# A change to a kernel

A Trainium2 kernel in raw Bass. Each change is traced through the code before it is run; then its result is given, and at the end why.

## The inputs

The reference program's inputs, by name, type and shape:

~~~text
x: float32 [16, 256, 128]
ctx_768: float32 [16, 64, 96]
mask_1x1xSxS2_bk0: bool [1, 1, 256, 64]
g_xattn: float32 [4]
g_ffn: float32 [4]
L0_xattn_Wq: float32 [128, 512]
L0_xattn_Wk: float32 [96, 512]
L0_xattn_Wv: float32 [96, 512]
L0_xattn_Wo: float32 [512, 128]
L0_xattn_bo: float32 [128]
L0_ffn_gate_w: float32 [8, 128]
L0_ffn_down_w: float32 [8, 64, 128]
L0_ffn_down_b: float32 [8, 64]
L0_ffn_up_w: float32 [8, 128, 64]
L0_ffn_up_b: float32 [8, 128]
L1_xattn_wq: float32 [128, 128]
L1_xattn_bq: float32 [128]
L1_xattn_wk: float32 [96, 128]
L1_xattn_bk: float32 [128]
L1_xattn_wv: float32 [96, 128]
L1_xattn_bv: float32 [128]
L1_xattn_wo: float32 [128, 128]
L1_xattn_bo: float32 [128]
L1_ffn_router_w: float32 [128, 8]
L1_ffn_router_b: float32 [8]
L1_ffn_we_gate: float32 [8, 128, 128]
L1_ffn_we_up: float32 [8, 128, 128]
L1_ffn_we_down: float32 [8, 128, 128]
L2_xattn_Wq: float32 [128, 1024]
L2_xattn_Wk: float32 [96, 1024]
L2_xattn_Wv: float32 [96, 1024]
L2_xattn_Wo: float32 [1024, 128]
L2_xattn_bo: float32 [128]
L2_ffn_gate_w: float32 [8, 128]
L2_ffn_gate_bias: float32 [8]
L2_ffn_w1: float32 [8, 128, 128]
L2_ffn_w3: float32 [8, 128, 128]
L2_ffn_w2: float32 [8, 128, 128]
L2_ffn_sw1: float32 [256, 128]
L2_ffn_sw3: float32 [256, 128]
L2_ffn_sw2: float32 [128, 256]
L3_xattn_ln_gamma: float32 [128]
L3_xattn_ln_beta: float32 [128]
L3_xattn_Wq: float32 [128, 1024]
L3_xattn_Wkv: float32 [96, 2048]
L3_xattn_Wo: float32 [1024, 128]
L3_xattn_bo: float32 [128]
L3_ffn_clip_x: float32 [1]
L3_ffn_clip_down: float32 [1]
L3_ffn_w_gate: float32 [352, 128]
L3_ffn_w_up: float32 [352, 128]
L3_ffn_w_down: float32 [128, 352]
~~~

## The kernel

This version passes the check below. Parts that the changes do not touch are left out, as marked.

~~~python
from contextlib import ExitStack
import concourse.bass as bass
from concourse import mybir
F32 = mybir.dt.float32
BF16 = mybir.dt.bfloat16
F32R = mybir.dt.float32r
U8 = mybir.dt.uint8
I32 = mybir.dt.int32
ALU = mybir.AluOpType
ACT = mybir.ActivationFunctionType
AX = mybir.AxisListType
ds = bass.ds
P = 128
BATCHES = 16
SEQ = 256
D = 128
KEYS = 64
DC = 96
TILES = BATCHES * SEQ // P
BANK = 512
GROUPS = TILES // 4
EPS = 1e-5
EXPERTS = 8
BN = 64
OPENING_BATCH = {12: -5, 13: -4, 14: -3}
MAGIC = 12582912.0
QMAX = 127.0
NEG = -1e30
BIG = 3e38
# ... lines 30 to 43 left out
ATTN = []
for _l, (_heads, _dh, _rows) in enumerate([(8, 64, DC), (16, 8, DC + 1), (16, 64, DC), (16, 64, DC)]):
    ATTN.append(Layer(_l, _heads, _dh, _rows, ATTN[:]))
FIRST, LAST = -5, 36
DRAIN = range(TILES - 2, TILES + 3)
OPENING = (-5, -4, -3)
OPENING_EXPERT = {0: -5, 2: -4, 4: -3}
class Signals:
    def __init__(self, sem):
# ... lines 53 to 58 left out
        self.f0_loaded = sem("f0_loaded")
# ... lines 60 to 62 left out
        self.consts_made = sem("consts_made")
# ... lines 64 to 114 left out
        self.f0_logits = sem("f0_logits")
        self.f0_exp = sem("f0_exp")
        self.f0_picks_T = sem("f0_picks_T")
        self.f0_gates_T = sem("f0_gates_T")
        self.f0_idx = sem("f0_idx")
        self.f0_T_evac = sem("f0_T_evac")
        self.f0_cols = sem("f0_cols")
        self.f0_cols_evac = sem("f0_cols_evac")
        self.table_warm = sem("table_warm")
        self.wd_made = sem("wd_made")
        self.wu_made = sem("wu_made")
        self.up0_done = sem("up0_done")
        self.act0_done = sem("act0_done")
        self.down0_done = sem("down0_done")
        self.x0_done = sem("x0_done")
        self.router_done = sem("router_done")
        self.router_evac = sem("router_evac")
        self.xnT_copied = sem("xnT_copied")
        self.w2_low = sem("w2_low")
# ... lines 134 to 169 left out
def opening(step):
    for t in OPENING:
        step(t, t % 4, t // 4)
def beside(step, t, between):
    step(t, t % 4, t // 4, between)
def steps(eng, step):
    for t in range(OPENING[-1] + 1, 4):
        step(t, t % 4, t // 4)
    with eng.Fori(1, 6) as i:
        for r in range(4):
            step(4 * i + r, r, i)
    for t in range(24, LAST):
        step(t, t % 4, t // 4)
def is_tile(n):
    return not isinstance(n, int) or 0 <= n < TILES
def is_pair(n):
    return not isinstance(n, int) or 0 <= n < BATCHES // 2
def is_batch(b):
    return not isinstance(b, int) or 0 <= b < BATCHES
def done(eng, sem, n):
    if not isinstance(n, int) or n >= 0:
        eng.wait_ge(sem, n + 1)
def link(eng, sm, count):
    def step_done(ins):
        count[0] += 1
        ins.then_inc(sm, 1)
        eng.wait_ge(sm, count[0])
    return step_done
def flamingo_program(nc, io):
    with ExitStack() as ctx:
        def sb(name, shape, dt=F32):
            return ctx.enter_context(nc.sbuf_tensor(name, shape, dt))
        def ps(name, shape, dt=F32):
            return ctx.enter_context(nc.psum_tensor(name, shape, dt))
        def sem(name):
            return ctx.enter_context(nc.semaphore(name))
        S = [ps("S0", [P, 1024]), ps("S1", [P, 1024])]
        PT = ps("PT", [P, 1024])
        GV = ps("GV", [P, BANK])
        OX = ps("OX", [P, BANK])
# ... lines 210 to 213 left out
        def wT_bank(c):
            return halves(S[1 - c // 2 % 2])[c % 2]
# ... lines 216 to 220 left out
        G = arena[:, 4096:8192].rearrange("p (n c) -> p n c", n=4)
        V = arena[:, 8192:10240].rearrange("p (n c) -> p n c", n=2)
# ... lines 223 to 229 left out
        M = sb("M", [P, 16, D])
        N = sb("N", [P, 16, D])
        ctx_b = sb("ctx_b", [P, 2, KEYS])
        ident = sb("ident", [P, P])
        ident_bf = sb("ident_bf", [P, P], BF16)
        ones = sb("ones", [P, P])
# ... lines 236 to 261 left out
        xT = sb("xT", [P, 2, P])
        stats2 = sb("stats2", [P, 4, 6])
        mv2 = sb("mv2", [P, 4, 2])
        rstd2 = sb("rstd2", [P, 4, 2])
        xn2 = sb("xn2", [P, 2, D])
        nmax = sb("nmax", [P, 2, 16])
        zsum = sb("zsum", [P, 2, 16])
        zinv = sb("zinv", [P, 2, 16])
        pT = sb("pT", [P, 2, 1024])
        wd_all = sb("wd_all", [P, EXPERTS * BN])
        wd_sel = arena[:, 2048:4096].rearrange("p (b c) -> p b c", b=BATCHES)
        wu_sel = arena[:, 8192:10240].rearrange("p (b d) -> p b d", b=BATCHES)
        h0 = arena[:, 7168:8192].rearrange("p (a t) -> p a t", a=4)
        db_in = sb("db_in", [8, BN])
        upb_in = sb("upb_in", [8, D])
        gwT = sb("gwT", [P, 2, 8])
        router_w = sb("router_w", [P, 8])
        router_b = sb("router_b", [P, 8])
        gbias = sb("gbias", [P, 8])
        pooled = sb("pooled", [P, BATCHES])
        picks0 = sb("picks0", [1, BATCHES, 2], I32)
# ... lines 283 to 286 left out
        ra = sb("ra", [P, TILES, 8])
# ... lines 288 to 321 left out
        row_scale = sb("row_scale", [P, D])
        magic = sb("magic", [P, 1])
        neg_magic = sb("neg_magic", [P, 1])
        moe1_flat = moe1[:, :, :, :].rearrange("p a e n -> p (a e n)")
        xq = moe1_flat[:, 0:2048].bitcast(BF16).rearrange("p (g t) -> p g t", g=GROUPS)
        y = moe1_flat[:, 2048:3072].rearrange("p (a q d) -> p a q d", a=2, q=4)
        silu3 = moe2_flat[:, 0:1536].rearrange("p (c t) -> p c t", c=3)
        hq = moe2_flat[:, 1536:3072].bitcast(BF16).rearrange("p (a c t) -> p a c t", a=2, c=3)
        s = Signals(sem)
        stored = [s.out_stored0, s.out_stored1]
        ffn_tiles = {1: 8, 2: 10}
        k0 = {1: 0, 2: GROUPS * 8}
        x_tok = io["x"].rearrange("b (h p) d -> p (b h) d", p=P)
        out_tok = io["out"].rearrange("b (h p) d -> p (b h) d", p=P)
        block = ctx.enter_context(nc.Block())
        @block.sync
        def _(sp):
            def load(dst, src, sm):
                sp.dma_start(dst, src).then_inc(sm, 16)
# ... lines 341 to 371 left out
            load(ln_g[:, :], io["L3_xattn_ln_gamma"].rearrange("(p a) -> p a", a=1), s.small_loaded)
            load(ln_b[:, :], io["L3_xattn_ln_beta"].rearrange("(p a) -> p a", a=1), s.small_loaded)
            load(bq_in[:, :], io["L1_xattn_bq"].rearrange("(p a) -> p a", a=1), s.small_loaded)
            load(wvT1[:, :], io["L1_v_T"], s.small_loaded)
            load(router_b[:, :], io["L1_ffn_router_b"].partition_broadcast(P), s.small_loaded)
            load(gbias[:, :], io["L2_ffn_gate_bias"].partition_broadcast(P), s.small_loaded)
            load(gwT[:, :, :].rearrange("p a e -> p (a e)"), io["gates_T"], s.small_loaded)
            load(mask_in[:, :, :], io["mask_1x1xSxS2_bk0"].rearrange("a b (h p) k -> p (a b h) k", p=P), s.small_loaded)
            sp.wait_ge(s.consts2, 4)
            load(wd_all[:, :], io["L0_down_T"], s.f0_loaded)
            for n in range(2):
                load(wu_all[BN * n:BN * n + BN, :], io["L0_up_T"], s.f0_loaded)
            load(upb_in[:, :], io["L0_ffn_up_b"], s.f0_loaded)
            load(db_in[:, :], io["L0_ffn_down_b"], s.f0_loaded)
            for n, w in enumerate(("we_gate", "we_up", "we_down")):
                load(moe1[:, n, :, :], io["L1_ffn_" + w].rearrange("e d f -> d e f"), s.f1_loaded)
            load(router_w[:, :], io["L1_ffn_router_w"], s.f1_loaded)
            for n, w in enumerate(("w1", "w3", "w2")):
                load(moe2_in[:, n, 0:8, :], io["L2_ffn_" + w].rearrange("e f d -> f e d"), s.f2_loaded)
# ... lines 391 to 404 left out
        W_LOADS = [64, 128, 192, 256]
        @block.gpsimd
        def _(pool):
            pool.memset(ident[:, :], 0.0).then_inc(s.consts_made, 1)
            pool.memset(ones[:, :], 1.0).then_inc(s.consts_made, 1)
            pool.memset(neg_half[:, :], -0.5).then_inc(s.consts_made, 1)
            pool.memset(eps[:, :], EPS).then_inc(s.consts_made, 1)
            pool.memset(magic[:, :], MAGIC).then_inc(s.consts_made, 1)
            pool.memset(neg_magic[:, :], -MAGIC).then_inc(s.consts_made, 1)
            pool.memset(hmask[:, :], 1.0).then_inc(s.consts_made, 1)
            pool.memset(q_in[:, :, :, :], 0.0).then_inc(s.consts_made, 1)
            pool.iota(rev[:, :], pattern=[[-1, 8]], base=8, channel_multiplier=0,
                      allow_small_or_imprecise_dtypes=True).then_inc(s.consts_made, 1)
            pool.wait_ge(s.consts_made, 9)
            pool.affine_select(out=ident[:, :], in_=ident[:, :], compare_op=ALU.not_equal, fill=1.0, base=0,
                               pattern=[[-1, P]], channel_multiplier=1).then_inc(s.consts2, 1)
            pool.affine_select(out=hmask[:, :], in_=hmask[:, :], compare_op=ALU.is_ge, fill=0.0, base=0,
                               pattern=[[-8, 16]], channel_multiplier=1).then_inc(s.consts2, 1)
            pool.wait_ge(s.consts2, 2)
            pool.tensor_copy(ident_bf[:, :], ident[:, :]).then_inc(s.consts2, 1)
            pool.affine_select(out=hmask[:, :], in_=hmask[:, :], compare_op=ALU.is_ge, fill=0.0, base=7,
                               pattern=[[8, 16]], channel_multiplier=-1).then_inc(s.consts2, 1)
            def attention(a):
                steps_of_layer = sum(TILES * (1 if b.l != 3 else 6) for b in ATTN[:a.l])
                per = 6 if a.l == 3 else 1
                def step(t, r, i, between=None):
                    T = a.tile0 + t
                    b = 2 * i + (r + 3) // 2
                    if r % 2 == 1 and is_batch(b):
                        par = ((r + 3) // 2) % 2
                        done(pool, s.v_done, a.fill0 + a.halves * (b - 2) + a.halves - 1)
                        pool.tensor_copy(ctx_b[0:DC + 1, par, :], ctxT[0:DC + 1, ds(b * KEYS, KEYS)]).then_inc(s.ctx_b_done, 1)
                    if a.l == 0 and isinstance(t, int) and t in (25, 27):
                        pool.wait_ge(s.small_loaded, SMALL)
# ... lines 439 to 442 left out
                    if is_tile(n):
                        j = r
                        done(pool, s.mv_done, a.tile0 + n)
                        pool.tensor_tensor(rstd[:, j, 0:1], mv[:, j, 1:2], eps[:, :], ALU.add).then_inc(s.rstd_step, 1)
                        pool.wait_ge(s.rstd_step, steps_of_layer + per * n + 1)
                        if a.l != 3:
                            pool.tensor_tensor(rstd[:, j, 1:2], rstd[:, j, 0:1], neg_half[:, :], ALU.pow).then_inc(s.rstd_done, 1)
                        else:
# ... lines 451 to 455 left out
                            pool.wait_ge(s.rstd_step, steps_of_layer + per * n + 4)
                            pool.tensor_tensor(rstd[:, j, 3:4], rstd[:, j, 3:4], eps[:, :], ALU.add).then_inc(s.rstd_step, 1)
                            pool.wait_ge(s.rstd_step, steps_of_layer + per * n + 5)
                            pool.tensor_tensor(rstd[:, j, 3:4], rstd[:, j, 3:4], neg_half[:, :], ALU.pow).then_inc(s.rstd_step, 1)
# ... lines 460 to 462 left out
                    if is_tile(n):
                        done(pool, s.mv2_done, a.tile0 + n)
                        pool.tensor_tensor(rstd2[:, q, 0:1], mv2[:, q, 1:2], eps[:, :], ALU.add).then_inc(s.rstd2_step, 1)
                        pool.wait_ge(s.rstd2_step, a.tile0 + n + 1)
                        pool.tensor_tensor(rstd2[:, q, 1:2], rstd2[:, q, 0:1], neg_half[:, :], ALU.pow).then_inc(s.rstd2_done, 1)
# ... lines 468 to 487 left out
            def split(high, low, src, sm, n):
                pool.tensor_copy(high, src).then_inc(sm, 1)
                pool.wait_ge(sm, n + 1)
                pool.tensor_tensor(low, src, high.bitcast(F32), ALU.subtract).then_inc(sm, 1)
            def split_tokens(l, g, par):
                split(xh[:, par, :].rearrange("p a t -> p (a t)"), xl[:, par, :].rearrange("p a t -> p (a t)"),
                      xnT[:, ds(g * BANK, BANK)], s.x_split, 2 * (GROUPS * (l - 1) + g))
            def moe_splits(l):
                E, K0 = ffn_tiles[l], k0[l]
                pool.wait_ge(s.xnT_copied, TILES * l)
                for g in range(2):
                    split_tokens(l, g, slice(g, g + 1))
                with pool.Fori(2, GROUPS) as g:
                    pool.wait_ge(s.gu_done, E * g + (K0 - E))
                    split_tokens(l, g, ds(g % 2, 1))
            pool.wait_ge(s.consts2, 4)
            pool.wait_ge(s.ctxT_evac, 2)
            step = attention(ATTN[0])
            opening(step)
            steps(pool, step)
            pool.wait_ge(s.g_done, ATTN[1].gfill0)
            pool.wait_ge(s.attn_w_loaded, W_LOADS[1])
            pool.tensor_copy(wq1, wq_in[:, 0:P]).then_inc(s.wq1_copied, 1)
            pool.wait_ge(s.out_done, TILES)
            pool.wait_ge(s.f0_loaded, F0)
            pool.wait_ge(s.f0_idx, 1)
            picked = [pool.alloc_register(f"down_pick{n}") for n in range(4)]
            for b in range(0, BATCHES, 2):
                pool.load(picked, picks0[0:1, b:b + 2, :].rearrange("p b k -> p (b k)"))
                for n in range(4):
                    e = pool.snap(picked[n], min_val=0, max_val=EXPERTS - 1)
                    ins = pool.tensor_copy(wd_sel[:, b + n // 2, BN * (n % 2):BN * (n % 2) + BN], wd_all[:, ds(e * BN, BN)])
                    if n % 2:
                        ins.then_inc(s.wd_made, 1)
            pool.wait_ge(s.m_evac, ATTN[2].mn0)
            pool.wait_ge(s.mn_done, ATTN[2].mn0)
            step = attention(ATTN[1])
            opening(step)
            steps(pool, step)
            moe_splits(1)
            qround = link(pool, s.q_round, [0])
            pool.wait_ge(s.q_step, Q3["inverses"])
            for n in range(9):
# ... lines 531 to 543 left out
            def over_partitions(n):
                pool.wait_ge(s.amax_done, n + 1)
                pool.partition_all_reduce(gmax[:, n:n + 1], amax1[:, n:n + 1], P, bass.bass_isa.ReduceOp.max).then_inc(s.gmax_done, 1)
            over_partitions(0)
            for g in range(2, GROUPS):
# ... lines 549 to 552 left out
            def add_y(g, r):
                done(pool, s.y_mul, g)
                pool.tensor_tensor(x[:, ds(4 * g, 4), :], y[:, r, :, :], x[:, ds(4 * g, 4), :], ALU.add).then_inc(s.y_done, 1)
            for r in range(2):
                add_y(r, r)
# ... lines 558 to 561 left out
        def _(act):
# ... lines 563 to 565 left out
            def gates():
                act.wait_ge(s.gates_loaded, GATES)
                act.activation(tg[:, :], gates_in[:, :], ACT.Tanh).then_inc(s.tg_made, 1)
                act.activation(sig[:, :], clip_in[:, :], ACT.Exp, scale=-1.0).then_inc(s.sig_exp, 1)
                act.wait_ge(s.tg_made, 1)
            def prep(a, between=None):
                K = a.K
# ... lines 573 to 586 left out
            def keys1(q):
                act.wait_ge(s.kT_done, q + 1)
                act.activation(kT[:, BANK * q:BANK * q + BANK], S[0][:, BANK * q:BANK * q + BANK], ACT.Copy).then_inc(s.m_evac, 1)
            def values1(q):
                a1 = ATTN[1]
                act.wait_ge(s.mn_done, a1.mn0 + q + 1)
                by_parity = N[0:a1.K, 8 * q:8 * q + 8, :].rearrange("p (c e) d -> p e c d", e=2)
                for e in range(2):
                    ins = act.activation(by_parity[:, e, :, :], n1_banks[q][e][0:a1.K, :].rearrange("p (c d) -> p c d", d=D),
                                         ACT.Identity, scale=tg[0:a1.K, 1:2])
                ins.then_inc(s.n_evac, 1)
            def attention(a):
                routed, rt0 = a.l in (1, 2), TILES * (a.l - 1)
                def step(t, r, i, between=None):
                    if a.l == 0 and isinstance(t, int):
                        if t in (32, 33):
# ... lines 603 to 622 left out
                    if is_tile(n):
                        done(act, s.xT2_done, a.tile0 + n)
                        dst = xn2T[:, (r + 1) % 2, :] if routed else xnT[:, ds(n * P, P)]
                        act.activation(dst, OX[:, P:2 * P], ACT.Copy, accum_out=token_sum[:, ds(n, 1)] if a.l == 0 else None).then_inc(s.xT2_evac, 1)
                    if routed and is_tile(t - 4):
                        done(act, s.router_done, rt0 + t - 4)
                        act.activation(lg[:, ds(t - 4, 1), :].rearrange("p a e -> p (a e)"), OX[:, 3 * P:3 * P + 8],
                                       ACT.Copy).then_inc(s.router_evac, 1)
                    def filled(k):
# ... lines 632 to 645 left out
                        if k == 0:
                            done(act, s.out_done, a.tile0 + 2 * b - 3)
                        act.activation(V[:, ((r + 2) // 2) % 2, BANK * k:BANK * k + BANK], GV[:, :], ACT.Copy).then_inc(s.v_evac, 1)
                    if a.halves == 2:
                        filled(0)
# ... lines 651 to 657 left out
                    if a.small and is_tile(t + 3):
                        done(act, s.q1_done, t + 3)
                        done(act, s.scores_done, a.tile0 + t + 1)
                        act.activation(qT[:, (r + 3) % 2, :], GV[:, 0:P], ACT.Identity, scale=a.scale, bias=bq_scaled[:, :]).then_inc(s.q1_evac, 1)
                    if between:
                        between()
                    filled(a.halves - 1)
                    if routed and is_tile(t - 3):
                        act.wait_ge(s.xT2_evac, a.tile0 + t - 2)
                        act.activation(xnT[:, ds((t - 3) * P, P)], xn2T[:, (r + 1) % 2, :], ACT.Copy).then_inc(s.xnT_copied, 1)
                return step
            prep(ATTN[0], gates)
# ... lines 670 to 682 left out
            def gelu(b):
                done(act, s.up0_done, b)
                done(act, s.down0_done, b - 4)
                act.activation(h0[:, b % 4, :], S[b // 2 % 2][:, BANK * (b % 2):BANK * (b % 2) + SEQ], ACT.Gelu,
                               bias=w0col[:, 1, b:b + 1]).then_inc(s.act0_done, 1)
# ... lines 688 to 695 left out
                def one(k, e):
                    done(act, s.gu_done, k)
                    done(act, s.hid_done, k - 2)
                    act.activation(silu[:, e % 2, :], S[0][:, BANK * (e % 2):BANK * (e % 2) + BANK], ACT.Silu).then_inc(s.silu_done, 1)
# ... lines 700 to 712 left out
            def second_exp():
                act.wait_ge(s.route_step, ROUTE["exp1_ready"])
                act.activation(r2[:, :], r1[:, :], ACT.Exp).then_inc(s.route_exp, 1)
# ... lines 716 to 736 left out
            def gate3(g):
                act.activation(xnT[:, ds(g * BANK, BANK)], xnT[:, ds(g * BANK, BANK)], ACT.Identity,
                               scale=sx[:, 1:2], bias=magic[:, :]).then_inc(s.x_scaled, 1)
            def integers_x(g):
                if isinstance(g, int) and g < 2:
                    act.wait_ge(s.x01_clamped, g + 1)
                else:
                    done(act, s.xq_clamped, g - 2)
                act.activation(xq[:, ds(g, 1), :].rearrange("p a t -> p (a t)"), xnT[:, ds(g * BANK, BANK)], ACT.Identity,
                               bias=neg_magic[:, :]).then_inc(s.xq_made, 1)
            def silu_of(g, c):
                done(act, s.gu3_done, 3 * g + c)
                done(act, s.h3_done, 3 * (g - 1) + c)
                src = S[0][:, BANK * c:BANK * c + BANK] if c < 2 else PT[:, 0:BANK]
                act.activation(silu3[:, c, :], src, ACT.Silu, scale=gscale[:, c:c + 1]).then_inc(s.silu3_done, 1)
            def group3(g):
                for c in range(3):
                    silu_of(g, c)
                if not isinstance(g, int) or g + 3 < GROUPS:
                    gate3(g + 3)
                if not isinstance(g, int) or g + 2 < GROUPS:
                    integers_x(g + 2)
# ... lines 759 to 768 left out
            def scale_h2(g):
                hv = hid3[:, 2, g * BANK:(g + 1) * BANK]
                act.activation(hv, hv, ACT.Identity, scale=sx[:, 3:4], bias=magic[:, :]).then_inc(s.h2_scaled, 1)
            def integers_h(g):
                done(act, s.h_scaled, g)
                done(act, s.h2_scaled, g)
                done(act, s.down3_done, g - 2)
                act.activation(hq[:, g % 2, :, :], hid3[:, :, g * BANK:(g + 1) * BANK], ACT.Identity, bias=neg_magic[:, :]).then_inc(s.hq_made, 1)
# ... lines 777 to 783 left out
        def _(dve):
            dve.memset(ctxT[DC:P, :], 1.0).then_inc(s.ctx_ones, 1)
            def prep(a):
                if a.l:
                    dve.wait_ge(s.add_row_made, 2 * a.l)
                dve.tensor_scalar(add_row[:, :], bo_in[:, a.l, :], tg[:, a.l:a.l + 1], 1.0 if a.small else 1.0 / a.H, ALU.mult, ALU.mult).then_inc(s.add_row_made, 1)
                dve.wait_ge(s.add_row_made, 2 * a.l + 1)
                row = N[DC:DC + 1, 0:a.H, :]
                bias = add_row[DC:DC + 1, :].unsqueeze(1).to_broadcast([1, a.H, D])
                if a.small:
                    dve.wait_ge(s.n_evac, a.mn0 + a.H // 8)
                    dve.tensor_tensor(row[:, 0, :], row[:, 0, :], add_row[DC:DC + 1, :], ALU.add).then_inc(s.add_row_made, 1)
                else:
                    dve.tensor_copy(row, bias).then_inc(s.add_row_made, 1)
            def attention(a):
                H = a.H
                W = H * KEYS
                def tokens(n):
                    return x[:, ds(n, 1), :].rearrange("p a d -> p (a d)")
                def step(t, r, i, between=None):
                    if is_tile(t - 1):
                        T, xt = a.tile0 + t - 1, tokens(t - 1)
                        dve.wait_ge(s.out_done, T + 1)
                        if a.l == 3:
                            dve.scalar_tensor_tensor(out=xt, in0=OX[:, 2 * P:3 * P], scalar=mask_row[:, (r + 1) % 2:(r + 1) % 2 + 1], in1=xt,
                                                     op0=ALU.add, op1=ALU.add).then_inc(s.x_done, 1)
                        else:
                            dve.tensor_tensor(xt, OX[:, 2 * P:3 * P], xt, ALU.add).then_inc(s.x_done, 1)
                    if is_tile(t + 4):
                        dve.bn_stats(stats[:, r, :], tokens(t + 4)).then_inc(s.stats_done, 1)
# ... lines 814 to 821 left out
                    if a.l == 3 and is_tile(t - 3):
                        dve.wait_ge(s.xn2_done, a.tile0 + t - 2)
                        dve.tensor_reduce(amax_x[:, ds(t - 3, 1)], xn2[:, (r + 1) % 2, :], AX.X, ALU.max,
                                          apply_absolute_value=True).then_inc(s.amax_x_done, 1)
                    if is_tile(t - 1):
                        dve.bn_stats(stats2[:, (r + 3) % 4, :], xt).then_inc(s.stats2_done, 1)
# ... lines 828 to 832 left out
                    if is_tile(n):
                        T, p, j = a.tile0 + n, r % 2, (r + 2) % 4
                        sc = S[p][:, 0:W].rearrange("p (h k) -> p h k", h=H)
                        dve.wait_ge(s.scores_done, T + 1)
                        dve.tensor_reduce(nmax[:, p, 0:H], sc, AX.X, ALU.max, negate=True).then_inc(s.max_done, 1)
                    if is_tile(t + 4):
                        dve.bn_aggr(mv[:, r, :], stats[:, r, :]).then_inc(s.mv_done, 1)
                    if is_tile(t - 1):
                        dve.bn_aggr(mv2[:, (r + 3) % 4, :], stats2[:, (r + 3) % 4, :]).then_inc(s.mv2_done, 1)
                    if is_tile(n):
                        dve.wait_ge(s.max_done, T + 1)
                        done(dve, s.turned, a.half0 + a.halves * (n - 4) + a.halves - 1)
                        dve.tensor_tensor(probs[:, j, 0:W].rearrange("p (h k) -> p h k", h=H), sc,
                                          nmax[:, p, 0:H].unsqueeze(2).to_broadcast([P, H, KEYS]), ALU.add).then_inc(s.sub_done, 1)
                    n = t + 1
                    if is_tile(n):
                        T, p, j = a.tile0 + n, (r + 1) % 2, (r + 1) % 4
                        dve.wait_ge(s.exp_done, T + 1)
                        dve.tensor_reduce(zsum[:, p, 0:H], probs[:, j, 0:W].rearrange("p (h k) -> p h k", h=H), AX.X,
                                          ALU.add).then_inc(s.sum_done, 1)
                        dve.wait_ge(s.sum_done, T + 1)
                        done(dve, s.probs_done, T - 2)
# ... lines 855 to 858 left out
                    if is_tile(n):
                        T = a.tile0 + n
# ... lines 861 to 881 left out
            def at(name):
                assert ROUTE[name] == route_count[0], (name, route_count[0])
# ... lines 884 to 889 left out
            dve.wait_ge(s.small_loaded, SMALL)
            dve.tensor_scalar(bq_scaled[:, :], bq_in[:, :], ATTN[1].scale, None, ALU.mult).then_inc(s.bq_made, 1)
            mstep = link(dve, s.mask_made, [0])
            mstep(dve.tensor_copy(mask_f[:, :, :], mask_in[:, :, :]))
# ... lines 894 to 909 left out
            at("exp0_ready")
            route(dve.scalar_tensor_tensor(out=A0, in0=E0, scalar=0.0, in1=rv, op0=ALU.is_equal, op1=ALU.mult))
            route(dve.tensor_reduce(T12[:, 0:1], A0, AX.X, ALU.max))
            route(dve.tensor_scalar(one, A0, T12[:, 0:1], None, ALU.is_equal))
            route(dve.scalar_tensor_tensor(out=B0, in0=one, scalar=-BIG, in1=E0, op0=ALU.mult, op1=ALU.add))
            route(dve.tensor_reduce(second, B0, AX.X, ALU.max))
            at("second0_ready")
            route(dve.scalar_tensor_tensor(out=A0, in0=B0, scalar=second, in1=rv, op0=ALU.is_equal, op1=ALU.mult))
            route(dve.tensor_reduce(T12[:, 1:2], A0, AX.X, ALU.max))
            at("picked0")
            route(dve.tensor_scalar(two, A0, T12[:, 1:2], None, ALU.is_equal))
            dve.wait_ge(s.f0_exp, 2)
            route(dve.scalar_tensor_tensor(out=total, in0=total, scalar=1e-8, in1=e2, op0=ALU.mult, op1=ALU.add))
            route(dve.tensor_scalar(total, total, 1.0, None, ALU.add))
            route(dve.reciprocal(first, total))
            route(dve.tensor_scalar(W12[:, 0:1], first, tg[0:16, 4:5], None, ALU.mult))
            route(dve.tensor_tensor(W12[:, 1:2], W12[:, 0:1], e2, ALU.mult))
            route(dve.tensor_scalar(Z0, one, W12[:, 0:1], None, ALU.mult))
            route(dve.scalar_tensor_tensor(out=Z0, in0=two, scalar=W12[:, 1:2], in1=Z0, op0=ALU.mult, op1=ALU.add))
            for k in range(2):
                route(dve.tensor_scalar(ra[0:16, 2 * k:2 * k + 2, :].rearrange("p a e -> p (a e)"), ident[0:16, 0:16], W12[:, k:k + 1], None, ALU.mult))
            at("gates0")
            dve.wait_ge(s.f0_picks_T, 1)
            dve.tensor_scalar(picks0[:, :, :].rearrange("p b k -> p k b"), GV[0:1, 0:32].rearrange("p (k b) -> p k b", k=2), -1.0, 8.0, ALU.mult, ALU.add).then_inc(s.f0_idx, 1)
            dve.wait_ge(s.f0_loaded, F0)
            dve.wait_ge(s.f0_idx, 1)
            dve.wait_ge(s.f0_cols_evac, 1)
            picked = [dve.alloc_register(f"up_pick{n}") for n in range(4)]
            def up_weights(b):
                if b % 2 == 0:
                    dve.load(picked, picks0[0:1, b:b + 2, :].rearrange("p b k -> p (b k)"))
                for k in range(2):
                    rows = slice(BN * k, BN * k + BN)
                    e = dve.snap(picked[2 * (b % 2) + k], min_val=0, max_val=EXPERTS - 1)
                    ins = dve.tensor_scalar(wu_sel[rows, b, :], wu_all[rows, ds(e * D, D)], w0col[rows, 0, b:b + 1], None, ALU.mult)
                ins.then_inc(s.wu_made, 1)
            def add0(b):
                done(dve, s.down0_done, b)
                xb = x[:, 2 * b:2 * b + 2, :].rearrange("p t d -> p (t d)")
                dve.tensor_tensor(xb, PT[:, BANK * (b % 2):BANK * (b % 2) + SEQ], xb, ALU.add).then_inc(s.x0_done, 1)
            for b in range(3):
                up_weights(b)
            prep(ATTN[1])
            step1 = attention(ATTN[1])
            for b in range(BATCHES):
                def batch():
                    if b + 3 < BATCHES:
                        up_weights(b + 3)
                    add0(b)
# ... lines 959 to 961 left out
                else:
                    batch()
            dve.wait_ge(s.x0_done, BATCHES)
            steps(dve, step1)
            def bct(v):
                return v.unsqueeze(2).to_broadcast([P, TILES, 8])
# ... lines 968 to 988 left out
                def product(k, e):
                    done(dve, s.silu_done, k)
                    done(dve, s.down_done, k - 2)
                    dve.tensor_tensor(hid[:, e % 2, :], S[1][:, BANK * (e % 2):BANK * (e % 2) + BANK], silu[:, e % 2, :],
                                      ALU.mult).then_inc(s.hid_done, 1)
                def gather(k, g, e):
                    done(dve, s.down_done, k)
                    done(dve, s.acc_done, k - 1)
                    for q in range(4):
                        xt = x[:, ds(4 * g + q, 1), :].rearrange("p a d -> p (a d)")
                        ins = dve.scalar_tensor_tensor(
                            out=xt, in0=PT[:, BANK * (e % 2) + P * q:BANK * (e % 2) + P * q + P],
                            scalar=gate[:, ds(4 * g + q, 1), e:e + 1].rearrange("p a b -> p (a b)"), in1=xt,
                            op0=ALU.mult, op1=ALU.add)
                    ins.then_inc(s.acc_done, 1)
# ... lines 1004 to 1016 left out
                    def product_gather():
                        if e + 1 < E:
                            product(K0 + E * g + e + 1, e + 1)
                        gather(K0 + E * g + e, g, e)
# ... lines 1021 to 1074 left out
            def clamp(g):
                xg = xnT[:, g * BANK:(g + 1) * BANK]
                done(dve, s.x_scaled, g)
                dve.tensor_scalar(xg, xg, MAGIC + QMAX, MAGIC - QMAX - 1.0, ALU.min, ALU.max).then_inc(s.x01_clamped, 1)
            def product(g, c):
                done(dve, s.silu3_done, 3 * g + c)
                src = S[1][:, BANK * c:BANK * c + BANK] if c < 2 else PT[:, BANK:2 * BANK]
                dve.scalar_tensor_tensor(out=hid3[:, c, ds(g * BANK, BANK)], in0=src, scalar=gscale[:, 3 + c:4 + c],
                                         in1=silu3[:, c, :], op0=ALU.mult, op1=ALU.mult).then_inc(s.h3_done, 1)
            def maximum(g):
                done(dve, s.h3_done, 3 * g + 2)
                dve.tensor_reduce(amax[:, ds(g, 1)], hid3[:, :, ds(g * BANK, BANK)], AX.XY, ALU.max, apply_absolute_value=True).then_inc(s.q3_step, 1)
# ... lines 1087 to 1105 left out
            def scale_h(g):
                hv = hid3[:, 0:2, g * BANK:(g + 1) * BANK]
                dve.tensor_scalar(hv, hv, sx[:, 3:4], MAGIC, ALU.mult, ALU.add).then_inc(s.h_scaled, 1)
            def clamp_h(g):
                hv = hq[:, g % 2, :, :]
                done(dve, s.hq_made, g)
                dve.tensor_scalar(hv, hv, QMAX, -QMAX - 1.0, ALU.min, ALU.max).then_inc(s.h_clamped, 1)
            def scale_y(g):
                r = g % 2
                done(dve, s.down3_done, g)
                done(dve, s.y_done, g - 2)
                dve.tensor_tensor(y[:, r, :, :], PT[:, BANK * r:BANK * r + BANK].rearrange("p (t d) -> p t d", d=D),
                                  row_scale[:, :].unsqueeze(1).to_broadcast([P, 4, D]), ALU.mult).then_inc(s.y_mul, 1)
# ... lines 1119 to 1127 left out
        def _(pe):
            def mm(out, lhsT, rhs, start=True, stop=True):
                return pe.matmul(out, lhsT, rhs, start=start, stop=stop)
            def keep_busy(count, bank):
                for _ in range(count):
                    mm(bank[:, 0:P], ones[:, :], ones[:, :])
# ... lines 1134 to 1142 left out
            def prep(a):
                K = a.K
# ... lines 1145 to 1174 left out
            def keys1():
                K = DC + 1
                pe.wait_ge(s.attn_w_loaded, W_LOADS[1])
                for q in range(2):
                    mm(S[0][:, BANK * q:BANK * q + BANK], wk_in[0:K, 0:P], ctxT[0:K, BANK * q:BANK * q + BANK]).then_inc(s.kT_done, 1)
            def values1(q):
                K = DC + 1
                pe.wait_ge(s.kvm_made, q + 1)
                if q == 1:
                    pe.wait_ge(s.m_evac, ATTN[1].mn0 + 1)
                for h in range(8):
                    cols = slice(P * (h // 2), P * (h // 2) + P)
                    ins = mm(n1_banks[q][h % 2][0:K, cols], (kvm_a, kvm_b)[q][:, h, :], wo_in[:, 0:P])
                ins.then_inc(s.mn_done, 1)
            def attention(a):
                H, K = a.H, a.K
                routed, rt0 = a.l in (1, 2), TILES * (a.l - 1)
                def step(t, r, i, between=None):
# ... lines 1193 to 1226 left out
                    if routed and is_tile(t - 4):
                        pe.wait_ge(s.xT2_evac, a.tile0 + t - 3)
                        if a.l == 1:
                            pe.wait_ge(s.f1_loaded, 64)
                        mm(OX[:, 3 * P:3 * P + 8], xn2T[:, r % 2, :], router_w[:, :] if a.l == 1 else gwT[:, 1, :]).then_inc(s.router_done, 1)
                    if is_tile(t + 3):
                        pe.wait_ge(s.xn_done, a.tile0 + t + 4)
                        pe.transpose(OX[:, 0:P], xn[:, (r + 3) % 2, :], ident[:, :]).then_inc(s.xT_done, 1)
                    if is_tile(t - 3):
                        pe.wait_ge(s.xn2_done, a.tile0 + t - 2)
                        pe.transpose(OX[:, P:2 * P], xn2[:, (r + 1) % 2, :], ident[:, :]).then_inc(s.xT2_done, 1)
                    def fill(k):
                        if r % 2 == 1:
# ... lines 1240 to 1253 left out
                        else:
# ... lines 1255 to 1258 left out
                            if k == 0:
                                pe.wait_ge(s.ctx_b_done, BATCHES * a.l + b + 1)
                                m = b + 1 if not isinstance(b, int) else min(b + 1, BATCHES - 1)
                                if a.small:
# ... lines 1263 to 1275 left out
                    def turn(k):
                        pe.wait_ge(s.probs_done, a.tile0 + t + 1)
                        done(pe, s.turned_evac, a.half0 + a.halves * (t - 1) + k)
                        for c in range(4):
                            o = BANK * k + P * c
                            ins = pe.transpose(PT[:, o:o + P], probs[:, r, o:o + P], ident[:, :])
                        ins.then_inc(s.turned, 1)
# ... lines 1283 to 1309 left out
                    if a.small and is_tile(t + 3):
# ... lines 1311 to 1313 left out
                        else:
                            done(pe, s.v_evac, a.fill0 + a.halves * (2 * i + (r + 1) // 2) + a.halves - 1)
                        mm(GV[:, 0:P], wq1, xT[:, (r + 3) % 2, :]).then_inc(s.q1_done, 1)
                    if between:
                        between()
# ... lines 1319 to 1331 left out
            pe.wait_ge(s.xT2_evac, TILES)
            pe.wait_ge(s.f0_loaded, F0)
            pe.wait_ge(s.small_loaded, SMALL)
            pe.wait_ge(s.n_evac, ATTN[2].mn0)
            keep_busy(WARM_POOLED, S[1])
            pe.wait_ge(s.route_step, ROUTE["pooled"])
            mm(OX[0:16, 0:8], pooled[:, :], gwT[:, 0, :]).then_inc(s.f0_logits, 1)
            keep_busy(WARM_PICKS, S[1])
            pe.wait_ge(s.route_step, ROUTE["picked0"])
            for k in range(2):
                ins = pe.transpose(GV[0:1, 16 * k:16 * k + 16], lg[0:16, 3, 2 + k:3 + k], ident[0:16, 0:16])
            ins.then_inc(s.f0_picks_T, 1)
            pe.wait_ge(s.route_step, ROUTE["gates0"])
            for n, v in enumerate((oh1[0:16, 0, :], oh2[0:16, 0, :], lg[0:16, 2, :])):
                ins = pe.transpose(PT[0:8, 16 * n:16 * n + 16], v, ident[0:16, 0:16])
            ins.then_inc(s.f0_gates_T, 1)
            pe.wait_ge(s.f0_T_evac, 1)
            for k in range(2):
                rows = slice(BN * k, BN * k + BN)
                mm(PT[rows, BANK:BANK + 16], ones[0:16, 0:BN], ra[0:16, 2 * k:2 * k + 2, :].rearrange("p a e -> p (a e)"))
                ins = mm(PT[rows, BANK + 16:BANK + 32], db_in[:, :], w0T[:, k, :])
            ins.then_inc(s.f0_cols, 1)
            pe.wait_ge(s.f0_idx, 1)
            pe.wait_ge(s.m_evac, ATTN[2].mn0)
            keep_busy(WARM_COLUMNS, S[1])
            pe.wait_ge(s.f0_cols_evac, 1)
            def up0(b):
                pe.wait_ge(s.wd_made, b + 1)
                done(pe, s.act0_done, b - 4)
                mm(S[b // 2 % 2][:, BANK * (b % 2):BANK * (b % 2) + SEQ], wd_sel[:, b, :], xnT[:, SEQ * b:SEQ * b + SEQ]).then_inc(s.up0_done, 1)
            def down0(b):
                o = BANK * (b % 2)
                pe.wait_ge(s.wu_made, b + 1)
                done(pe, s.act0_done, b)
                done(pe, s.x0_done, b - 2)
                mm(PT[:, o:o + SEQ].rearrange("p (q d) -> p q d", q=2), w0T[:, 2, b:b + 1].to_broadcast([8, P]),
                   upb_in[:, :].unsqueeze(1).to_broadcast([8, 2, D]), stop=False)
                for q in range(2):
                    ins = mm(PT[:, o + P * q:o + P * q + P], h0[:, b % 4, P * q:P * q + P], wu_sel[:, b, :], start=False, stop=q == 1)
                ins.then_inc(s.down0_done, 1)
# ... lines 1372 to 1375 left out
            for b in range(BATCHES):
                def batch():
                    if b + 3 < BATCHES:
                        up0(b + 3)
                    down0(b)
                if b in OPENING_BATCH:
                    beside(step1, OPENING_BATCH[b], batch)
                else:
                    batch()
            pe.wait_ge(s.x0_done, BATCHES)
            def moe(l, step, down_w):
                E, K0 = ffn_tiles[l], k0[l]
# ... lines 1388 to 1400 left out
                def down(k, e):
                    done(pe, s.hid_done, k)
                    done(pe, s.acc_done, k - 2)
                    for q in range(4):
                        o = BANK * (e % 2) + P * q
                        ins = mm(PT[:, o:o + P], hid[:, e % 2, P * q:P * q + P], down_w[:, e, :])
                    ins.then_inc(s.down_done, 1)
# ... lines 1408 to 1419 left out
                    def next_gate_up():
                        if e + 1 < E:
                            gate_up(K0 + E * g + e + 1, g, e + 1)
# ... lines 1423 to 1454 left out
            for n in range(3):
# ... lines 1456 to 1459 left out
                ins.then_inc(s.q_done, 1)
            mm(GV[:, 0:D], ones[:, :], row_d[:, :]).then_inc(s.q3_rs, 1)
            pe.wait_ge(s.q_evac, 4)
            def gate_up3(g):
                done(pe, s.xq_made, g)
                rhs = xq[:, ds(g, 1), :].rearrange("p a t -> p (a t)")
                for c in range(3):
                    done(pe, s.silu3_done, 3 * (g - 1) + c)
                    mm(S[0][:, BANK * c:BANK * c + BANK] if c < 2 else PT[:, 0:BANK], wq3[:, 0, c, :], rhs)
                    done(pe, s.h3_done, 3 * (g - 1) + c)
                    mm(S[1][:, BANK * c:BANK * c + BANK] if c < 2 else PT[:, BANK:2 * BANK], wq3[:, 1, c, :], rhs).then_inc(s.gu3_done, 1)
            gate_up3(0)
            with pe.Fori(1, GROUPS) as g:
                gate_up3(g)
            def down3(g, r):
                done(pe, s.h_clamped, g)
                if not isinstance(g, int) or g >= 2:
                    done(pe, s.y_mul, g - 2)
                for q in range(4):
                    for c in range(3):
                        ins = mm(PT[:, BANK * r + P * q:BANK * r + P * q + P], hq[:, r, c, P * q:P * q + P], wq3[:, 2, c, :],
                                 start=(c == 0), stop=(c == 2))
                ins.then_inc(s.down3_done, 1)
            pe.wait_ge(s.h3_done, 3 * GROUPS)
            down3(0, 0)
            down3(1, 1)
            with pe.Fori(1, 4) as i:
                for r in range(2):
                    down3(2 * i + r, r)
GATES = 5 * 16
SMALL = 11 * 16
F0 = 5 * 16
WARM_UP, WARM_WEIGHTS, WARM_MN, WARM_DRAIN = 8, 2, 6, 2
WARM_POOLED, WARM_PICKS, WARM_COLUMNS = 4, 14, 6
ROUTE = {"pooled": 1, "exp0_ready": 3, "second0_ready": 8, "picked0": 10, "gates0": 20, "exp1_ready": 33, "exp2_ready": 42}
Q3 = {"inverses": 6, "weights": 10, "x_scale": 3, "h_scale": 3 + GROUPS + 2}
_INS = ["x", "ctx_768", "mask_1x1xSxS2_bk0", "g_xattn", "g_ffn",
        "L0_xattn_Wq", "L0_xattn_Wk", "L0_xattn_Wv", "L0_xattn_Wo", "L0_xattn_bo",
        "L0_ffn_down_b", "L0_ffn_up_b",
        "L1_xattn_wq", "L1_xattn_bq", "L1_xattn_wk", "L1_xattn_bk",
        "L1_xattn_wo", "L1_xattn_bo",
        "L1_ffn_router_w", "L1_ffn_router_b", "L1_ffn_we_gate", "L1_ffn_we_up", "L1_ffn_we_down",
        "L2_xattn_Wq", "L2_xattn_Wk", "L2_xattn_Wv", "L2_xattn_Wo", "L2_xattn_bo",
        "L2_ffn_gate_bias", "L2_ffn_w1", "L2_ffn_w3", "L2_ffn_w2", "L2_ffn_sw1", "L2_ffn_sw3",
# ... lines 1504 to 1506 left out
def kernel(**inputs):
    import numpy as np
    import concourse.bacc as bacc
    from concourse.bass_utils import run_bass_kernel_spmd
    nc = bacc.Bacc("TRN2", target_bir_lowering=False, num_devices=1)
    arrays, io = {}, {}
    laid_out = {
        "gates_T": np.concatenate([np.asarray(inputs["L0_ffn_gate_w"]).T, np.asarray(inputs["L2_ffn_gate_w"]).T], axis=1),
        "L1_v_T": np.concatenate([np.asarray(inputs["L1_xattn_wv"]), np.asarray(inputs["L1_xattn_bv"])[None, :]], axis=0).T,
        "L0_down_T": np.asarray(inputs["L0_ffn_down_w"]).transpose(2, 0, 1).reshape(D, EXPERTS * BN),
        "L0_up_T": np.asarray(inputs["L0_ffn_up_w"]).transpose(2, 0, 1).reshape(BN, EXPERTS * D),
    }
    for name in _INS:
        laid_out[name] = inputs[name]
    for name in laid_out:
        a = np.ascontiguousarray(laid_out[name])
        arrays[f"in_{name}"] = a
        io[name] = nc.dram_tensor(f"in_{name}", a.shape, mybir.dt.from_np(a.dtype), kind="ExternalInput").ap()
    io["out"] = nc.dram_tensor("out", (BATCHES, SEQ, D), F32, kind="ExternalOutput").ap()
# ... lines 1526 to 1529 left out
~~~

## The check

Each version is built for the chip and then run in the instruction-level simulator with its race detector on. The run must end, and the outputs must be finite and agree with the reference within bounds. A version can fail by a data race, a semaphore race, a deadlock, NaN or inf, wrong values, a read of memory that it has not written, or a refusal by the build. The simulator fills memory that was never written with NaN and refuses most reads of bytes that still belong to an earlier tile. The race detector takes semaphore waits and drains, with what follows from them, as order. Queue order serves between TensorE's matmuls and transposes, except in the row-tile case below; on another engine it does not order a compute instruction's write after an earlier compute instruction's read, whatever the distance. It also counts as data races, when nothing orders them, two engines on one PSUM bank and 32-partition quadrant, reads included; two matmuls from different row tiles of one tiling mode into one bank and quadrant; and two Pool instructions in which different Q7 cores both read or both write the same 16 partitions, the cores being counted from each operand's start partition. A wait on an engine's compute instruction covers its earlier compute instructions. Most reads of SBUF or PSUM bytes last written under another tensor's name are refused, padding included.

## Change 1, to the kernel above

~~~diff
--- before.py
+++ after.py
@@ -121,7 +121,12 @@
         self.f0_cols = sem("f0_cols")
         self.f0_cols_evac = sem("f0_cols_evac")
         self.table_warm = sem("table_warm")
-        self.wd_made = sem("wd_made")
+        self.wd_made0 = sem("wd_made0")
+        self.wd_made1 = sem("wd_made1")
+        self.wd_made2 = sem("wd_made2")
+        self.wd_made3 = sem("wd_made3")
+        self.f0_rows = sem("f0_rows")
+        self.f0_rows_T = sem("f0_rows_T")
         self.wu_made = sem("wu_made")
         self.up0_done = sem("up0_done")
         self.act0_done = sem("act0_done")
@@ -268,7 +273,8 @@
         zsum = sb("zsum", [P, 2, 16])
         zinv = sb("zinv", [P, 2, 16])
         pT = sb("pT", [P, 2, 1024])
-        wd_all = sb("wd_all", [P, EXPERTS * BN])
+        rows0 = sb("rows0", [P, 2 * BATCHES], I32)
+        row_base = sb("row_base", [P, 1])
         wd_sel = arena[:, 2048:4096].rearrange("p (b c) -> p b c", b=BATCHES)
         wu_sel = arena[:, 8192:10240].rearrange("p (b d) -> p b d", b=BATCHES)
         h0 = arena[:, 7168:8192].rearrange("p (a t) -> p a t", a=4)
@@ -328,6 +334,7 @@
         silu3 = moe2_flat[:, 0:1536].rearrange("p (c t) -> p c t", c=3)
         hq = moe2_flat[:, 1536:3072].bitcast(BF16).rearrange("p (a c t) -> p a c t", a=2, c=3)
         s = Signals(sem)
+        wd_made = [s.wd_made0, s.wd_made1, s.wd_made2, s.wd_made3]
         stored = [s.out_stored0, s.out_stored1]
         ffn_tiles = {1: 8, 2: 10}
         k0 = {1: 0, 2: GROUPS * 8}
@@ -378,7 +385,6 @@
             load(gwT[:, :, :].rearrange("p a e -> p (a e)"), io["gates_T"], s.small_loaded)
             load(mask_in[:, :, :], io["mask_1x1xSxS2_bk0"].rearrange("a b (h p) k -> p (a b h) k", p=P), s.small_loaded)
             sp.wait_ge(s.consts2, 4)
-            load(wd_all[:, :], io["L0_down_T"], s.f0_loaded)
             for n in range(2):
                 load(wu_all[BN * n:BN * n + BN, :], io["L0_up_T"], s.f0_loaded)
             load(upb_in[:, :], io["L0_ffn_up_b"], s.f0_loaded)
@@ -415,7 +421,9 @@
             pool.memset(q_in[:, :, :, :], 0.0).then_inc(s.consts_made, 1)
             pool.iota(rev[:, :], pattern=[[-1, 8]], base=8, channel_multiplier=0,
                       allow_small_or_imprecise_dtypes=True).then_inc(s.consts_made, 1)
-            pool.wait_ge(s.consts_made, 9)
+            pool.iota(row_base[:, :], pattern=[[0, 1]], base=8 * P, channel_multiplier=1,
+                      allow_small_or_imprecise_dtypes=True).then_inc(s.consts_made, 1)
+            pool.wait_ge(s.consts_made, 10)
             pool.affine_select(out=ident[:, :], in_=ident[:, :], compare_op=ALU.not_equal, fill=1.0, base=0,
                                pattern=[[-1, P]], channel_multiplier=1).then_inc(s.consts2, 1)
             pool.affine_select(out=hmask[:, :], in_=hmask[:, :], compare_op=ALU.is_ge, fill=0.0, base=0,
@@ -510,15 +518,12 @@
             pool.tensor_copy(wq1, wq_in[:, 0:P]).then_inc(s.wq1_copied, 1)
             pool.wait_ge(s.out_done, TILES)
             pool.wait_ge(s.f0_loaded, F0)
-            pool.wait_ge(s.f0_idx, 1)
-            picked = [pool.alloc_register(f"down_pick{n}") for n in range(4)]
-            for b in range(0, BATCHES, 2):
-                pool.load(picked, picks0[0:1, b:b + 2, :].rearrange("p b k -> p (b k)"))
-                for n in range(4):
-                    e = pool.snap(picked[n], min_val=0, max_val=EXPERTS - 1)
-                    ins = pool.tensor_copy(wd_sel[:, b + n // 2, BN * (n % 2):BN * (n % 2) + BN], wd_all[:, ds(e * BN, BN)])
-                    if n % 2:
-                        ins.then_inc(s.wd_made, 1)
+            pool.wait_ge(s.f0_rows, 1)
+            for b in range(BATCHES):
+                for k in range(2):
+                    n = BATCHES * k + b
+                    pool.indirect_dma_start(wd_sel[:, b, BN * k:BN * k + BN], None, io["L0_down_T"],
+                                            bass.IndirectOffsetOnAxis(ap=rows0[:, n:n + 1], axis=0)).then_inc(wd_made[b % 4], 16)
             pool.wait_ge(s.m_evac, ATTN[2].mn0)
             pool.wait_ge(s.mn_done, ATTN[2].mn0)
             step = attention(ATTN[1])
@@ -916,7 +921,11 @@
             at("second0_ready")
             route(dve.scalar_tensor_tensor(out=A0, in0=B0, scalar=second, in1=rv, op0=ALU.is_equal, op1=ALU.mult))
             route(dve.tensor_reduce(T12[:, 1:2], A0, AX.X, ALU.max))
+            for k in range(2):
+                route(dve.tensor_scalar(ra[0:16, 4 + 2 * k:6 + 2 * k, :].rearrange("p a e -> p (a e)"), ident[0:16, 0:16], T12[:, k:k + 1], None, ALU.mult))
             at("picked0")
+            dve.wait_ge(s.f0_rows_T, 1)
+            dve.tensor_scalar(rows0[:, :], GV[:, 32:64], -float(P), row_base[:, :], ALU.mult, ALU.add).then_inc(s.f0_rows, 1)
             route(dve.tensor_scalar(two, A0, T12[:, 1:2], None, ALU.is_equal))
             dve.wait_ge(s.f0_exp, 2)
             route(dve.scalar_tensor_tensor(out=total, in0=total, scalar=1e-8, in1=e2, op0=ALU.mult, op1=ALU.add))
@@ -1339,6 +1348,10 @@
             keep_busy(WARM_PICKS, S[1])
             pe.wait_ge(s.route_step, ROUTE["picked0"])
             for k in range(2):
+                ins = mm(GV[:, 32 + 16 * k:48 + 16 * k], ones[0:16, :], ra[0:16, 4 + 2 * k:6 + 2 * k, :].rearrange("p a e -> p (a e)"))
+            ins.then_inc(s.f0_rows_T, 1)
+            pe.wait_ge(s.f0_rows, 1)
+            for k in range(2):
                 ins = pe.transpose(GV[0:1, 16 * k:16 * k + 16], lg[0:16, 3, 2 + k:3 + k], ident[0:16, 0:16])
             ins.then_inc(s.f0_picks_T, 1)
             pe.wait_ge(s.route_step, ROUTE["gates0"])
@@ -1356,7 +1369,7 @@
             keep_busy(WARM_COLUMNS, S[1])
             pe.wait_ge(s.f0_cols_evac, 1)
             def up0(b):
-                pe.wait_ge(s.wd_made, b + 1)
+                pe.wait_ge(wd_made[b % 4], 32 * (b // 4 + 1))
                 done(pe, s.act0_done, b - 4)
                 mm(S[b // 2 % 2][:, BANK * (b % 2):BANK * (b % 2) + SEQ], wd_sel[:, b, :], xnT[:, SEQ * b:SEQ * b + SEQ]).then_inc(s.up0_done, 1)
             def down0(b):
@@ -1488,10 +1501,10 @@
                     down3(2 * i + r, r)
 GATES = 5 * 16
 SMALL = 11 * 16
-F0 = 5 * 16
+F0 = 4 * 16
 WARM_UP, WARM_WEIGHTS, WARM_MN, WARM_DRAIN = 8, 2, 6, 2
 WARM_POOLED, WARM_PICKS, WARM_COLUMNS = 4, 14, 6
-ROUTE = {"pooled": 1, "exp0_ready": 3, "second0_ready": 8, "picked0": 10, "gates0": 20, "exp1_ready": 33, "exp2_ready": 42}
+ROUTE = {"pooled": 1, "exp0_ready": 3, "second0_ready": 8, "picked0": 12, "gates0": 22, "exp1_ready": 35, "exp2_ready": 44}
 Q3 = {"inverses": 6, "weights": 10, "x_scale": 3, "h_scale": 3 + GROUPS + 2}
 _INS = ["x", "ctx_768", "mask_1x1xSxS2_bk0", "g_xattn", "g_ffn",
         "L0_xattn_Wq", "L0_xattn_Wk", "L0_xattn_Wv", "L0_xattn_Wo", "L0_xattn_bo",
@@ -1513,7 +1526,7 @@
     laid_out = {
         "gates_T": np.concatenate([np.asarray(inputs["L0_ffn_gate_w"]).T, np.asarray(inputs["L2_ffn_gate_w"]).T], axis=1),
         "L1_v_T": np.concatenate([np.asarray(inputs["L1_xattn_wv"]), np.asarray(inputs["L1_xattn_bv"])[None, :]], axis=0).T,
-        "L0_down_T": np.asarray(inputs["L0_ffn_down_w"]).transpose(2, 0, 1).reshape(D, EXPERTS * BN),
+        "L0_down_T": np.asarray(inputs["L0_ffn_down_w"]).transpose(0, 2, 1).reshape(EXPERTS * D, BN),
         "L0_up_T": np.asarray(inputs["L0_ffn_up_w"]).transpose(2, 0, 1).reshape(BN, EXPERTS * D),
     }
     for name in _INS:
~~~

### Trace

1. Hunks in order.
 - Signals: `wd_made` becomes `wd_made0..3`; `f0_rows` and `f0_rows_T` are new.
 - SBUF: `wd_all` (512 fp32 columns) goes; `rows0` [128, 32] I32 and `row_base` [128, 1] fp32 come.
 - Python list `wd_made` of four semaphores.
 - SP: the `wd_all` load is dropped.
 - Pool constants: an `iota` into `row_base`; the wait goes from 9 to 10.
 - Pool: the register-indexed copies become 32 indirect DMAs into `wd_sel` (arena 2048:4096), each adding 16; the wait moves from `f0_idx` to `f0_rows`.
 - DVE: two route steps into `ra[0:16, 4:8, :]`, a wait on `f0_rows_T`, a write of `rows0` from `GV[:, 32:64]`.
 - PE: two matmuls into `GV[:, 32:64]`, then a wait on `f0_rows`.
 - PE `up0`: wait on `wd_made[b % 4]` for `32 * (b // 4 + 1)`.
 - `F0` 80 to 64; ROUTE counts from `picked0` on rise by 2; the DRAM layout of `L0_down_T` changes.

2. Load counts. The remaining `f0_loaded` loads are two of `wu_all`, `upb_in` and `db_in`: 4 × 16 = 64, the new `F0`. No printed line still reads `wd_all`.

3. Route counts. `second0_ready` stands at 8. The multiply into A0 and the reduce give 10, the two new writes give 12, which is `picked0`. Then `two`, two steps for `total`, the reciprocal, two for W12, two for Z0, and two writes of `ra` make 10 more: 22, which is `gates0`. The later names rise by the same 2. The asserts in `at` agree where printed.

4. Index values. `rev` is 8 - e, so T12 holds 8 - e. The new DVE step forms a diagonal [16, 16] matrix from T12; ones[0:16, :] as stationary operand spreads the column sums to 128 partitions. `rows0` = (8 - e) × (-128) + 1024 + p = 128e + p. For e = 0, p = 0 it is 0; for e = 7, p = 127 it is 1023, the last row of the 1024-row tensor. Small integers are exact here.

5. Weight layout. Formerly `wd_all[d, e*64 + n]` was weight [e, n, d]. The new transpose (0, 2, 1) puts weight [e, n, d] at row 128e + d, column n. The gather for b, k uses column 16k + b of `rows0`, matching the [k, b] order of the matmul output. The destination is [128, 64], one 256-byte row per partition. Values are right.

6. Is `row_base` written before DVE reads it? Pool fills it before `pool.wait_ge(s.consts_made, 10)`, and every later Pool instruction follows that wait. DVE's route work comes after layer 0 attention, which depends on Pool's `rstd_done`. That orders it. The iota starts at partition 0, so each Q7 core writes its own 16 rows. Other engines' waits on `consts_made`, if any, are in left-out lines; nine stays the count of the first nine Pool instructions.

7. Is `GV` clear of collisions? PE writes columns 32:64 after `route_step` 12 and increments `f0_rows_T`. DVE reads after that wait. PE then waits `f0_rows` before transposing into the same bank, so DVE and PE do not overlap. Earlier evacuations of `GV` lie in partly left-out attention code; the PE waits on `xT2_evac` and `n_evac` stand before this block. Each matmul has start set and nothing accumulates across them.

8. Can the handshake stick? PE needs route step 12, which DVE reaches without PE beyond `f0_logits`. DVE needs `f0_rows_T`, which PE gives next. PE then needs `f0_rows`, which DVE gives next. Pool only needs `f0_rows`. No cycle. The `ra` rows 4:8 are produced and waited on by `picked0`; whether a left-out alias uses them cannot be seen.

9. Operand rules. DVE takes a PSUM input, an immediate and an SBUF [P, 1] scalar, with int32 output in SBUF, as the write of `picks0` does in kind. Indirect DMA is issued from GpSimd, where the Trainium skill's DMA page places it, with DRAM source and SBUF destination. SBUF shrinks by 2048 - 128 - 4 bytes per partition.

10. Old content of arena 2048:4096. Pool still waits `out_done` for TILES before the first gather, and `f0_rows` follows PE's waits above. Removed is only the wait on `f0_idx`, whose data the gathers do not use. The arena uses by left-out prep lines stay unseen.

11. Completion semaphores, by hand. For b = 0 two DMAs add 16 each to `wd_made0`; b = 1, 2, 3 go to the others; b = 4 adds 32 more to `wd_made0`, then b = 8 and b = 12. The Pool loop has no wait between these issues: all 32 DMAs may be in flight. `up0(0)` waits `wd_made0 >= 32`. Is the 32 made only of b = 0's increments?

12. Each SWDGE DMA posts +1 from each of 16 engines as that engine finishes. The Trainium skill's DMA page says the engines finish independently and that two in-flight DMAs on one semaphore let a wait at a multiple of 16 pass before the earlier one has landed; it asks for one semaphore per in-flight slot. Here engines 0 to 14 may finish both DMAs of b = 0 (30) and one of b = 4 (15 more, total 45) while engine 15 has posted nothing. The wait for 32 passes and `up0(0)` reads `wd_sel[:, 0, :]` partly unlanded.

13. Does some line hold back b = 4? A reuse gate would be a Pool wait on `up0_done` or on `wd_made0 >= 32` before issuing b = 4; none stands in the printed loop. Middle trip: `up0(5)` waits `wd_made1 >= 64` while b = 9 and 13 also feed it. Last trip: `up0(12)` waits 128, the full total, and is sound; so are 13, 14 and 15. The first twelve waits are ambiguous.

14. Two DMAs for one b on one semaphore alone would be sound, since the full 32 would be waited for. The fault is the sharing across b and b + 4. Four semaphores only lengthen the distance between sharers.

15. Weighing. Values, counts, GV handshake and operands hold up. The unordered increments on `wd_made0..3` can meet the waits of `up0(0)` to `up0(11)`, and nothing printed closes this. The resulting early read of `wd_sel` is a consequence of the same fault; the ambiguous wait is met first. The forecast is a semaphore race, with the residual chance that increments from one Pool queue are taken as ordered.

Verdict before the run: it fails with a semaphore race (chance of passing: 22 in 100).

### Result

The version failed with a semaphore race.

~~~text
SemaphoreRace: PE (I-8589) waits for semaphore $171 wd_made0 >= 32, which can be met by Pool (I-384) (incremented it to 16), Pool (I-387) (incremented it to 32) and also by Pool (I-408) (incremented it to 48), Pool (I-411) (incremented it to 64): on hardware the wait may pass after either.
~~~

## Trying a fix

Step 13 found it: PE's `wd_made0 >= 32` should count b = 0's gathers (I-384, I-387), but b = 4's (I-408, I-411) are issued without a gate. Pool must wait for each semaphore's earlier total before reusing it; this keeps four semaphores and covers all four.

~~~diff
--- before.py
+++ after.py
@@ -521,4 +521,6 @@
             pool.wait_ge(s.f0_rows, 1)
             for b in range(BATCHES):
+                if b >= 4:
+                    pool.wait_ge(wd_made[b % 4], 32 * (b // 4))
                 for k in range(2):
                     n = BATCHES * k + b
~~~

Before batch b is issued, Pool sees `32 * (b // 4)`, the full total of that semaphore's earlier gathers, so the new increments come after all those counted by `up0(b - 4)`. Pool waits only on DMAs already issued, so no deadlock cycle appears, and no count changes. The residual risk is a hidden fault: an alias of `ra` rows 4 to 7, the widened use of `GV`, or the gather's values. Chance of passing: 86 in 100.

The patched version passed the check.

The run confirms the repair in the simulator; the version was not run on a chip. It cures the fault: each reuse of a semaphore now follows its earlier total. "Pool must wait for each semaphore's earlier total" is too strong: increments ordered after PE's own wait, as by a Pool wait on `up0_done`, are safe too, and a semaphore for each batch, made in `Signals`, would also do. Given up is the overlap of all 32 gathers: at most eight are now in flight, and Pool waits before each batch from b = 4 on although their destinations are disjoint.

## Why change 1 failed

The deciding rule is in the Trainium skill's DMA page: a DMA's engines post their +1s independently, so a later DMA in flight on the same semaphore can fill the count that a wait takes for an earlier one; the page asks for one semaphore per slot in flight. The two gathers of one batch make up one slot and may share one, since their whole total is awaited. Before the change Pool's own copies raised `wd_made`, once per batch and in Pool's order, so its counts could not mix.

A chip could be harmed too: `up0(0)` could multiply partly stale `wd_sel`. The page reports stale partitions on trn2 from such sharing; this kernel on a chip is not run.

The trace in hindsight. The cause was reached, and steps 11 to 13 decided it. The count of twelve ambiguous waits is right, since only `up0(12)` to `up0(15)` wait for the full 128. The residual chance in step 15, that one Pool queue's increments are taken as ordered, did not hold. The patched version keeps the index arithmetic, the `GV` handshake, the new `L0_down_T` layout and `F0`, and its pass speaks for them in the simulator only. Steps 6, 7, 8 and 10 leaned partly on left-out lines: other waits on `consts_made`, earlier uses of `GV`, aliases of `ra`, and arena use.

To carry over. When DMAs rotate over a few semaphores, check that something holds back the next slot's DMAs on each semaphore until the increments that an earlier wait counts have all come, or until that wait has passed. A cumulative threshold below the final total is otherwise ambiguous.
